# A change to a kernel

A Trainium2 kernel in raw Bass. Each change is traced through the code before it is run; then its result is given, and at the end why.

## The inputs

From the reference program:

~~~python
kernel_name = 'mk_flamingo_gated_d1_seqx_r8_a2ba96'
~~~

The reference program's inputs, by name, type and shape:

~~~text
x: float32 [4, 256, 256]
ctx_1024: float32 [4, 256, 128]
fside_BxSx2_0: float32 [4, 256, 2]
g_xattn: float32 [1]
g_ffn: float32 [1]
L0_xattn_Wq: float32 [256, 256]
L0_xattn_Wkv: float32 [128, 512]
L0_xattn_Wout: float32 [256, 256]
L0_xattn_bout: float32 [256]
L0_ffn_sw1: float32 [2, 256, 176]
L0_ffn_sb1: float32 [2, 176]
L0_ffn_sw2: float32 [2, 176, 256]
L0_ffn_sb2: float32 [2, 256]
L0_ffn_rw1: float32 [32, 256, 176]
L0_ffn_rb1: float32 [32, 176]
L0_ffn_rw2: float32 [32, 176, 256]
L0_ffn_rb2: float32 [32, 256]
L0_ffn_router_w: float32 [256, 32]
L0_ffn_router_b: float32 [32]
~~~

## The kernel

This version passes the check below. Parts that the changes do not touch are left out, as marked.

~~~python
from contextlib import ExitStack
import numpy as np
import concourse.bass as bass
from concourse import mybir
ALU = mybir.AluOpType
ACT = mybir.ActivationFunctionType
AX = mybir.AxisListType
F32 = mybir.dt.float32
F32R = mybir.dt.float32r
BF16 = mybir.dt.bfloat16
P = 128
WARM_UP, WARM_START = 14, 8
# ... lines 13 to 16 left out
):
    B, N, D = x.shape
    C = ctx.shape[2]
    HD = 8
    H = D // HD
    NT = B * N // P
    TB = N // P
    KD = D // P
    GH = 4
# ... lines 26 to 31 stand in the diff
    EPS = 1e-5
    NS, _, HID = sw1.shape
    NE = rw1.shape[0]
    TOPK = 6
    RT = NE * HID // P
    assert RT * P == NE * HID and HALF == BANK and C == P
# ... lines 38 to 43 stand in the diff
        def sb(name, shape, dt=F32, where=keep):
            return where.enter_context(nc.sbuf_tensor(name, shape, dt))
        def sem(name):
            return keep.enter_context(nc.semaphore(name))
        x_sb = sb("x_sb", [P, NT, D])
        gx = sb("gx", [P, 1])
        gf = sb("gf", [P, 1])
        ident = sb("ident", [P, P])
        ident_b = sb("ident_b", [P, P], BF16)
# ... lines 53 to 58 left out
        wout_sb = sb("wout_sb", [P, KD, D])
        bout_sb = sb("bout_sb", [P, D])
# ... lines 61 to 63 left out
        b1cols = sb("b1cols", [P, TILES])
        b1half = sb("b1half", [P, SHT])
        b2_sb = sb("b2_sb", [NE + NS, D])
        attn = sb("attn", [P, NT, D])
# ... lines 68 to 70 left out
        def sa(name, shape, dt=F32):
            return sb(name, shape, dt, early)
# ... lines 73 to 81 left out
        xn = sa("xn", [P, B, TB, D])
        xnT = sa("xnT", [P, B, TB, KD, P])
        ctxT = sa("ctxT", [P, NT, P])
        qk32 = [sa(f"qk32{i}", [P, 2, TB, D]) for i in range(2)]
        Qx = sa("Qx", [P, NT, H, HR], F32R)
        Kx = sa("Kx", [P, NT, H, HR], F32R)
# ... lines 88 to 98 stand in the diff
                  for v in probs]
        early.close()
        w1h = [sb(f"w1h{i}", [P, KD, P], F32R) for i in range(3)]
        w1l = [sb(f"w1l{i}", [P, KD, P], F32R) for i in range(3)]
        w2h = [sb(f"w2h{i}", [P, D], F32R) for i in range(3)]
        w2l = [sb(f"w2l{i}", [P, D], F32R) for i in range(3)]
        hot = sb("hot", [3 * NE, NE], BF16)
        owner = sb("owner", [3 * NE, RT * P], BF16)
# ... lines 107 to 112 left out
        xT32 = sb("xT32", [P, KD, TOK])
        xTh = sb("xTh", [P, KD, TOK], F32R)
        xTl = sb("xTl", [P, KD, TOK], F32R)
# ... lines 116 to 128 left out
        psum = keep.enter_context(nc.psum_tensor("psum", [P, 8, BANK], F32))
        banks = [psum[:, i, :] for i in range(8)]
        x_ld = [sem(f"x_ld{b}") for b in range(B)]
        w_ld = [sem(f"w_ld{c}") for c in range(2)]
        pos_ld, ctx_ld, wq_ld, wkv_ld, gate_ld, out_w_ld, bias_ld, b2_ld = (
            sem(n) for n in ("pos_ld", "ctx_ld", "wq_ld", "wkv_ld", "gate_ld", "out_w_ld", "bias_ld", "b2_ld"))
        ws_ld = sem("ws_ld")
# ... lines 136 to 142 stand in the diff
            sem(n) for n in ("ang_ok", "trig_ok", "xn_ok", "xT_mm", "xT_ok", "cT_mm", "cT_ok"))
        q_mm, kv_mm, rot_ok, qkv_read, hi_ok, lo_ok, v_ok = (
            sem(n) for n in ("q_mm", "kv_mm", "rot_ok", "qkv_read", "hi_ok", "lo_ok", "v_ok"))
        t_mm, t_ok, s_mm, s_max, mhi_ok, m_ok, t2_mm, q2_ok, st_mm, exp_ok, pv_mm, o_ok, ot_mm, rd_ok, norm_ok = (
# ... lines 147 to 169 stand in the diff
            return v.partition_broadcast(n)
        block = keep.enter_context(nc.Block())
        @block.sync
        def _(sp):
            for b in range(B):
                sp.dma_start(x_sb[:, TB * b:TB * b + TB, :], xf[:, TB * b:TB * b + TB, :]).then_inc(x_ld[b], 16)
            sp.dma_start(wq_sb[:, :, :], wq.rearrange("(k p) n -> p k n", p=P)).then_inc(wq_ld, 16)
            sp.dma_start(wkv_sb[:, :], wkv).then_inc(wkv_ld, 16)
            sp.dma_start(wout_sb[:, :, :], wout.rearrange("(k p) n -> p k n", p=P)).then_inc(out_w_ld, 16)
            sp.dma_start(rtw_sb[:, :, :], router_w.rearrange("(k p) n -> p k n", p=P)).then_inc(out_w_ld, 16)
            sp.dma_start(bout_sb[:, :], rows_to_partitions(bout, P)).then_inc(out_w_ld, 16)
            sp.dma_start(rtb_sb[:, :], rows_to_partitions(router_b, P)).then_inc(out_w_ld, 16)
            sp.dma_start(b2_sb[0:NE, :], rb2).then_inc(b2_ld, 16)
            sp.dma_start(b2_sb[NE:NE + NS, :], sb2).then_inc(b2_ld, 16)
            sp.wait_ge(b1_clear, 1)
            sp.dma_start(b1rows[0:RT, :], rb1.rearrange("e h -> (e h)").rearrange("(t p) -> t p", p=P)).then_inc(bias_ld, 16)
# ... lines 186 to 188 left out
            sp.dma_start(b1rows[SB_ROW + SFULL:TILES, 0:SREST],
                         sflat[SFULL * P:NS * HID].rearrange("(t p) -> t p", t=1)).then_inc(bias_ld, 16)
            sp.wait_ge(kd_clear, 1)
            for i in range(GROUPS):
                sp.wait_ge(t_ok, i + 1)
                if i >= 4:
                    sp.wait_ge(st_mm, 4 * (i - 3))
# ... lines 196 to 202 stand in the diff
            for c in range(2):
                e0, e1 = c * NE // 2, (c + 1) * NE // 2
                for k in range(KD):
                    sp.dma_start(w1d[:, k, e0:e1, :], w1v[:, k, e0:e1, :]).then_inc(w_ld[c], 16)
                t0, t1 = c * RT // 2, (c + 1) * RT // 2
                sp.dma_start(w2[:, t0:t1, :], w2v[:, t0:t1, :]).then_inc(w_ld[c], 16)
            for b in range(B):
                sp.wait_ge(res_ok, b + 1)
                sp.dma_start(of[:, TB * b:TB * b + TB, :], res[:, TB * b:TB * b + TB, :]).then_inc(stored, 16)
            sp.wait_ge(stored, 16 * B)
        @block.gpsimd
        def _(pool):
            steps = [0]
            def then(ins):
                steps[0] += 1
                ins.then_inc(pool_step, 1)
                pool.wait_ge(pool_step, steps[0])
            pool.memset(b1rows[:, :], 0.0).then_inc(b1_clear, 1)
            then(pool.memset(ident[:, :], 0.0))
            then(pool.affine_select(out=ident[:, :], in_=ident[:, :], compare_op=ALU.not_equal, fill=1.0,
                                    base=0, pattern=[[-1, P]], channel_multiplier=1))
            pool.tensor_copy(ident_b[:, :], ident[:, :]).then_inc(ident_ok, 1)
            pool.memset(Qx[:, :, :, R_MAX:HR].bitcast(F32), 0.0).then_inc(pads_ok, 1)
# ... lines 226 to 233 stand in the diff
                q32, k32 = (qk32[b % 2][:, n].rearrange("p t (h d) -> p t h d", d=HD) for n in range(2))
# ... lines 235 to 266 stand in the diff
                cols = slice(half * HALF, (half + 1) * HALF)
# ... lines 268 to 279 stand in the diff
                pool.wait_ge(w_ld[c], 16 * (KD + 1))
                with pool.Fori(c * RT // 4, (c + 1) * RT // 4) as it:
                    for j in range(2):
                        t = it * 2 + (SHT + j)
                        k = (SHT + j) % 2
                        r = it * 2 + j
                        src1 = w1[:, :, bass.ds(r * P, P)]
# ... lines 287 to 289 left out
                        pool.tensor_copy(w1h[k][:, :, :], src1).then_inc(ws_hi, 1)
                        pool.wait_ge(ws_hi, t * 2 + 1)
                        pool.nop().then_inc(pool_sync, 1)
                        pool.tensor_tensor(w1l[k][:, :, :], src1, w1h[k][:, :, :], ALU.subtract).then_inc(ws_ok, 1)
                        pool.wait_ge(y_mm, t - 1)
                        pool.nop().then_inc(pool_sync, 1)
                        pool.tensor_copy(w2h[k][:, :], src2).then_inc(ws_hi, 1)
                        pool.wait_ge(ws_hi, t * 2 + 2)
                        pool.nop().then_inc(pool_sync, 1)
                        pool.tensor_tensor(w2l[k][:, :], src2, w2h[k][:, :], ALU.subtract).then_inc(ws_ok, 1)
        @block.scalar
        def _(act):
            act.dma_start(pos_sb[:, :, :], pos.rearrange("b (t p) a -> p (b t) a", p=P)).then_inc(pos_ld, 16)
            act.dma_start(ctx_sb[:, :, :], ctx.rearrange("b (t p) c -> p (b t) c", p=P)).then_inc(ctx_ld, 16)
            act.dma_start(gx[:, :], rows_to_partitions(g_xattn, P)).then_inc(gate_ld, 16)
# ... lines 305 to 307 left out
            def square_root(n, tiles):
                act.wait_ge(veps_ok, n)
                act.activation(root[:, tiles], veps[:, tiles], ACT.Sqrt).then_inc(root_ok, 1)
            def evacuate(b):
                act.wait_ge(xT_mm, b + 1)
                act.activation(xnT[:, b], A_XT[b % 2].rearrange("p (t k q) -> p t k q", t=TB, k=KD), ACT.Copy).then_inc(xT_ok, 1)
            for c in range(2):
                act.wait_ge(cT_mm, c + 1)
                act.activation(ctxT[:, c * NT // 2:(c + 1) * NT // 2, :], A_CT[c].rearrange("p (t q) -> p t q", q=P),
                               ACT.Copy).then_inc(cT_ok, 1)
# ... lines 318 to 330 stand in the diff
                rows = slice(TB * b, TB * b + TB)
                q32, k32 = (qk32[b % 2][:, n].rearrange("p t (h d) -> p t h d", d=HD) for n in range(2))
                act.wait_ge(rot_ok, 2 * b + 1)
                act.activation(Kx[:, rows, :, 0:HD], k32, ACT.Copy).then_inc(hi_ok, 1)
                act.activation(Kx[:, rows, :, HD:2 * HD], k32, ACT.Copy)
                act.wait_ge(rot_ok, 2 * b + 2)
                act.activation(Qx[:, rows, :, 0:HD], q32, ACT.Copy).then_inc(hi_ok, 1)
                act.activation(Qx[:, rows, :, 2 * HD:3 * HD], q32, ACT.Copy).then_inc(qkv_read, 1)
# ... lines 339 to 342 left out
            for k in range(KD):
                act.dma_start(w1s[:, k, :].rearrange("p (e h) -> p e h", h=HID),
                              sw1.rearrange("e (k p) h -> p k e h", p=P)[:, k]).then_inc(ws_ld, 16)
            sflat2 = sw2.rearrange("e h n -> (e h) n")
            act.dma_start(w2s[:, 0:SFULL, :], sflat2[0:SFULL * P, :].rearrange("(t p) n -> p t n", p=P)).then_inc(ws_ld, 16)
            act.dma_start(w2s[0:SREST, SFULL, :], sflat2[SFULL * P:NS * HID, :]).then_inc(ws_ld, 16)
            for b in range(B):
# ... lines 350 to 355 left out
                if b == B - 2:
                    evacuate_t(1)
                    act.wait_ge(gate_ld, 32)
                    act.activation(gx[:, :], gx[:, :], ACT.Tanh).then_inc(act_step, 1)
                    act.activation(gf[:, :], gf[:, :], ACT.Tanh).then_inc(act_step, 1)
            def exponentials(g, n):
                kt, hp = n // 2, n % 2
                if n == 0 and g >= 2:
                    act.wait_ge(pv_mm, 2 * (g - 1))
                act.wait_ge(st_mm, 4 * g + n + 1)
                act.activation(probs[g % 2][:, kt, 2 * hp:2 * hp + 2, :],
                               ST_BANK[(4 * g + n) % 3][:, :].rearrange("p (h q) -> p h q", h=2),
# ... lines 368 to 395 stand in the diff
                    act.wait_ge(pj_mm, b - 1)
                act.activation(attnT[:, b % 2], C_AT.rearrange("p (t k q) -> p t k q", t=TB, k=KD), ACT.Copy).then_inc(aT_ok, 1)
# ... lines 398 to 404 stand in the diff
                cols = slice(TB * b * P, TB * (b + 1) * P)
                act.activation(xT32[:, :, cols].rearrange("p k (t q) -> p k t q", t=TB),
                               C_XT[b].rearrange("p (t k q) -> p k t q", t=TB, k=KD), ACT.Copy).then_inc(x2T_ok, 1)
            def second_rows_high(b):
                cols = slice(TB * b * P, TB * (b + 1) * P)
                act.wait_ge(x2T_ok, b + 1)
# ... lines 411 to 419 stand in the diff
            act.activation(lgT[:, :], C_RTT[:, 0:N], ACT.Copy).then_inc(lgT_ok, 1)
            second_rows_high(B - 1)
            act.wait_ge(sub_ok, 1)
            act.activation(pr[:, :, :], lg[:, :, :], ACT.Exp).then_inc(pexp_ok, 1)
            act.wait_ge(b1_ok, 2)
            def relu_static(u):
# ... lines 426 to 430 left out
                act.activation(hr[half][0:rows, :], H_BANK[half][0:rows, :], ACT.Relu,
                               bias=b1half[0:rows, t:t + 1], scale=1.0 / NS).then_inc(relu_ok, 1)
# ... lines 433 to 435 left out
                act.activation(hh[t % 2][0:rows, half * HALF:(half + 1) * HALF], hr[half][0:rows, :],
                               ACT.Copy).then_inc(hh_ok, 1)
            for u in range(2 * SHT):
                relu_static(u)
            for n, half in enumerate((1, 0)):
                act.wait_ge(gT_mm, n + 2)
                act.activation(gTf[:, half * HALF:(half + 1) * HALF], G_BANK[half][0:NE + NS, :],
                               ACT.Copy).then_inc(gTf_ok, 1)
            with act.Fori(0, RT // 2) as it:
                for j in range(2):
                    for half in range(2):
# ... lines 447 to 450 left out
                        act.activation(hr[half][:, :], H_BANK[half][:, :], ACT.Relu,
                                       bias=b1cols[:, bass.ds(it * 2 + j, 1)]).then_inc(relu_ok, 1)
# ... lines 453 to 456 left out
        def _(dve):
            steps = [0]
            def then(ins):
                steps[0] += 1
                ins.then_inc(dve_step, 1)
                dve.wait_ge(dve_step, steps[0])
# ... lines 463 to 487 left out
            def variances(first, n):
                rows = slice(first, first + n)
                for t in range(first, first + n):
                    ins = dve.bn_aggr(mv[:, t, :], stats[:, t, :])
                then(ins)
                dve.tensor_scalar(veps[:, rows], mv[:, rows, 1], EPS, None, ALU.add).then_inc(veps_ok, 1)
# ... lines 494 to 507 left out
            def multiply_turns(b, n, psum):
# ... lines 509 to 511 left out
                src = psum.rearrange("p t (h d) -> p t h d", d=HD)
                if b >= 2:
                    dve.wait_ge(rot_ok, 2 * (b - 1))
# ... lines 515 to 518 left out
            def add_turns(b, n):
# ... lines 520 to 526 left out
                dve.tensor_tensor(pairs[2][:, :, 1], pairs[0][:, :, 1], pairs[1][:, :, 0], ALU.add).then_inc(rot_ok, 1)
# ... lines 528 to 536 left out
            dve.tensor_copy(cos8[:, :, :, :], trig[:, 1].unsqueeze(3).to_broadcast([P, NT, 4, 2]))
            dve.tensor_copy(sin8[:, :, :, 0], trig[:, 0])
            then(dve.tensor_scalar(sin8[:, :, :, 1], trig[:, 0], -1.0, None, ALU.mult))
            for b in range(B):
                dve.wait_ge(v_ok, TB * (b + 1))
# ... lines 542 to 552 stand in the diff
                    dve.wait_ge(m_ok, i - 1)
                dve.wait_ge(s_mm, 4 * i + n + 1)
# ... lines 555 to 604 stand in the diff
            residual(B - 1)
# ... lines 606 to 611 stand in the diff
                                  C_RT[:, t * P:(t + 1) * P].rearrange("p (b e) -> p b e", b=B),
                                  rtb_sb[:, :].unsqueeze(1).to_broadcast([P, B, NE]), ALU.add).then_inc(lg_ok, 1)
            def per_expert(v):
                return v.unsqueeze(2).to_broadcast([P, NT, NE])
            dve.wait_ge(lg_ok, TB)
            then(dve.tensor_reduce(red[:, 0], lg[:, :, :], AX.X, ALU.max))
            dve.tensor_tensor(lg[:, :, :], lg[:, :, :], per_expert(red[:, 0]), ALU.subtract).then_inc(sub_ok, 1)
# ... lines 619 to 653 left out
            with dve.Fori(0, RT // 2) as it:
                for j in range(2):
                    for half in range(2):
# ... lines 657 to 659 left out
                        cols = slice(half * HALF, (half + 1) * HALF)
# ... lines 661 to 682 left out
        def _(pe):
# ... lines 684 to 704 left out
            def keys_values(b):
# ... lines 706 to 709 left out
                for t in range(TB):
                    pe.matmul(A_KV[b % 2][:, t, :], ctxT[:, TB * b + t, :], wkv_sb[:, :], start=True, stop=True).then_inc(kv_mm, 1)
            def queries(b):
# ... lines 713 to 720 left out
                ins.then_inc(q_mm, 1)
# ... lines 722 to 733 left out
            def transposes(i):
                b, g = i // NG, i % NG
                if g == 0:
                    pe.wait_ge(qkv_read, b + 1)
# ... lines 738 to 748 stand in the diff
                qt, hp = n // 2, n % 2
                if n == 0:
                    pe.wait_ge(kd_ld[i % 4], 64 * (i // 4 + 1))
                    pe.wait_ge(t_ok, i + 1)
                if 4 * i + n >= 2:
# ... lines 754 to 768 stand in the diff
                if n == 0:
                    pe.wait_ge(q2_ok, i + 1)
                if 4 * i + n >= 3:
                    pe.wait_ge(exp_ok, 4 * i + n - 2)
                for h in range(2):
                    ins = pe.matmul(ST_BANK[(4 * i + n) % 3][:, h * N:(h + 1) * N],
                                    Kd[i % 4][:, 2 * hp + h, kt * P:(kt + 1) * P], QT[i % 2][:, :], start=True, stop=True)
                ins.then_inc(st_mm, 1)
# ... lines 777 to 795 stand in the diff
            transposes(0)
            queries(3)
            pe.wait_ge(bias_ld, 48)
            pe.wait_ge(xT_ok, 4)
            pe.transpose(A_B1[:, 0:TILES], b1rows[:, :], ident[0:TILES, 0:TILES]).then_inc(b1_mm, 1)
            transposes(1)
# ... lines 802 to 818 stand in the diff
                        ins = pe.transpose(C_AT[:, n:n + P], attn[:, TB * b + t, k * P:(k + 1) * P], ident[:, :])
                ins.then_inc(aT_mm, 1)
# ... lines 821 to 833 stand in the diff
                new, shifted, weighted = i < GROUPS, 0 <= i - 1 < GROUPS, 0 <= i - 2 < GROUPS
                if new:
                    scores(i, 0)
                    scores(i, 1)
# ... lines 838 to 854 stand in the diff
                if new:
                    scores(i, 3)
                if weighted:
                    values(i - 2, 1)
# ... lines 859 to 869 stand in the diff
                pe.wait_ge(xn2_ok, TB * (b + 1))
                for t in range(TB):
                    for k in range(KD):
                        n = (t * KD + k) * P
                        ins = pe.transpose(C_XT[b][:, n:n + P], xn2[:, b, t, k * P:(k + 1) * P], ident[:, :])
                ins.then_inc(x2T_mm, 1)
            def router_scores(b):
                pe.wait_ge(x2T_ok, b + 1)
# ... lines 878 to 881 left out
            def hidden(t, k2, rows, halves=(0, 1), r=None):
                for half in halves:
                    u = t * 2 + half
                    if not isinstance(t, int) or t:
                        pe.wait_ge(relu_ok, u - 1)
                        pe.wait_ge(hl_ok, u - 1)
                    pe.wait_ge(ws_ok, t * 2 + 1)
                    cols = slice(half * HALF, (half + 1) * HALF)
# ... lines 890 to 899 stand in the diff
                    if r is not None:
                        if isinstance(r, int) and r == 0 and half == 0:
                            pe.wait_ge(gTf_ok, 2)
                        pe.matmul(G_BANK[half], owner[:, bass.ds(r * P, P)], gT3[:, cols],
                                  start=True, stop=True).then_inc(g_mm, 1)
            def result(t, k2, rows, halves=(0, 1), first=False, last=False):
                pe.wait_ge(ws_ok, t * 2 + 2)
                for half in halves:
                    pe.wait_ge(hl_ok, t * 2 + half + 1)
                    cols = slice(half * HALF, (half + 1) * HALF)
# ... lines 910 to 925 left out
            ins.then_inc(rt_mm, 1)
            hidden(0, 0, P, halves=(1,))
            pe.wait_ge(lg_ok, TB)
            for t in range(SHT - 1):
                hidden(t + 1, t + 1, P if t + 1 < SFULL else SREST)
                result(t, t, P, first=(t == 0)).then_inc(y_mm, 1)
# ... lines 932 to 936 left out
            for t in range(NT):
                ins = pe.transpose(G_BANK[0].bitcast(BF16)[0:3 * NE, t * P:(t + 1) * P],
                                   gparts[:, t].rearrange("p a e -> p (a e)"), ident_b[:, :])
            ins.then_inc(gT_mm, 1)
            gates_transposed(1)
# ... lines 942 to 948 stand in the diff
                for half in range(2):
                    pe.matmul(Y_BANK[2 * k + half], b2_sb[:, k * P:(k + 1) * P],
                              gTf[:, half * HALF:(half + 1) * HALF], start=False, stop=False, skip_group_check=True)
            with pe.Fori(0, RT // 2 - 1) as it:
                for j in range(2):
                    t = it * 2 + (SHT + j)
                    hidden(t + 1, (SHT + j + 1) % 2, P, r=it * 2 + (j + 1))
                    result(t, (SHT + j) % 2, P).then_inc(y_mm, 1)
            hidden(TILES - 1, (TILES - 1) % 2, P, r=RT - 1)
            for half in range(2):
                result(TILES - 2, (TILES - 2) % 2, P, halves=(half,))
                result(TILES - 1, (TILES - 1) % 2, P, halves=(half,), last=True).then_inc(y_done, 1)
# ... lines 961 to 990 left out
~~~

## The check

Each version is built for the chip and then run in the instruction-level simulator with its race detector on. The run must end, and the outputs must be finite and agree with the reference within bounds. A version can fail by a data race, a semaphore race, a deadlock, NaN or inf, wrong values, a read of memory that it has not written, or a refusal by the build. The simulator fills memory that was never written with NaN and refuses most reads of bytes that still belong to an earlier tile.

## Change 1, to the kernel above

~~~diff
--- before.py
+++ after.py
@@ -26,6 +26,8 @@
     HR = P // GH
     NG = H // GH
     GROUPS = B * NG
+    PAIRS = GROUPS // 2
+    SLOT = HR // 2
     TOK = B * N
     HALF = TOK // 2
     SCALE = float(1.0 / np.sqrt(np.float32(HD)))
@@ -38,6 +40,7 @@
     SFULL, SREST = divmod(NS * HID, P)
     SHT = SFULL + 1
     TILES = SHT + RT
+    OWNERS = 2
     SB_ROW = RT
     R_MAX = 3 * HD
     with ExitStack() as keep:
@@ -88,11 +91,13 @@
         Vx = sa("Vx", [P, NT, H, HR])
         QK = [sa(f"QK{i}", [P, 2, N], F32R) for i in range(4)]
         Kd = [sa(f"Kd{i}", [P, GH, N], F32R) for i in range(4)]
+        Mx = [sa(f"Mx{i}", [P, TB, GH, HR], BF16) for i in range(2)]
         QT = [sa(f"QT{i}", [P, N], F32R) for i in range(2)]
         nmax = [sa(f"nmax{i}", [P, TB, GH]) for i in range(2)]
         probs = [sa(f"probs{i}", [P, TB, GH, N]) for i in range(2)]
         oT = [sa(f"oT{i}", [P, N]) for i in range(2)]
-        rden = [sa(f"rden{i}", [P, TB, GH]) for i in range(2)]
+        rden = [sa(f"rden{i}", [P, TB, 2, GH]) for i in range(2)]
+        Vpairs = Vx[:, :, :, :].rearrange("p n (m s h) r -> p n m s h r", s=2, h=GH)
         attnT = Vx[:, 3].rearrange("p h r -> p (h r)").rearrange("p (b t k q) -> p b t k q", b=2, t=TB, k=KD)
         xn2 = Vx[:, 4:6].rearrange("p a h r -> p (a h r)").rearrange("p (b t d) -> p b t d", b=B, t=TB)
         turned = [v[:, :, :, :].rearrange("p t h n -> p (t h n)").rearrange("p (n s t c) -> p n s t c", n=2, s=2, t=TB)
@@ -136,7 +141,7 @@
         warm, turn_mul = sem("warm"), sem("turn_mul")
         lgT_mm, lgT_ok = sem("lgT_mm"), sem("lgT_ok")
         b1_clear, ident_ok, pads_ok, pool_step = sem("b1_clear"), sem("ident_ok"), sem("pads_ok"), sem("pool_step")
-        kd_clear, v_pads_ok = sem("kd_clear"), sem("v_pads_ok")
+        kd_clear, v_pads_ok, m_clear = sem("kd_clear"), sem("v_pads_ok"), sem("m_clear")
         dve_step, act_step = sem("dve_step"), sem("act_step")
         veps_ok, root_ok = sem("veps_ok"), sem("root_ok")
         ang_ok, trig_ok, xn_ok, xT_mm, xT_ok, cT_mm, cT_ok = (
@@ -147,23 +152,28 @@
             sem(n) for n in ("t_mm", "t_ok", "s_mm", "s_max", "mhi_ok", "m_ok", "t2_mm", "q2_ok",
                              "st_mm", "exp_ok", "pv_mm", "o_ok", "ot_mm", "rd_ok", "norm_ok"))
         kd_ld = [sem(f"kd_ld{i}") for i in range(4)]
-        aT_mm, aT_ok, pj_mm, xn2_ok, x2T_mm, x2T_ok, rt_mm, lg_ok, xl_ok, pj_ok, xb_ok = (
-            sem(n) for n in ("aT_mm", "aT_ok", "pj_mm", "xn2_ok", "x2T_mm", "x2T_ok", "rt_mm", "lg_ok", "xl_ok", "pj_ok", "xb_ok"))
+        aT_mm, aT_ok, pj_mm, xn2_ok, x2T_mm, x2T_ok, rt_mm, lg_ok, pj_ok, xb_ok = (
+            sem(n) for n in ("aT_mm", "aT_ok", "pj_mm", "xn2_ok", "x2T_mm", "x2T_ok", "rt_mm", "lg_ok", "pj_ok", "xb_ok"))
         b1_mm, b1_ok, sub_ok, pexp_ok, gates_ok, gparts_ok, gT_mm, gTf_ok, gT3_ok, owner_ok = (
             sem(n) for n in ("b1_mm", "b1_ok", "sub_ok", "pexp_ok", "gates_ok", "gparts_ok", "gT_mm", "gTf_ok", "gT3_ok", "owner_ok"))
         half_ok, ws_hi, ws_ok, h_mm, g_mm, relu_ok, hg_ok, hh_ok, hl_ok, y_mm, act_sync, pool_sync = (
             sem(n) for n in ("half_ok", "ws_hi", "ws_ok", "h_mm", "g_mm", "relu_ok", "hg_ok", "hh_ok", "hl_ok", "y_mm", "act_sync", "pool_sync"))
         y_done, yb_mm, res_ok, stored = (sem(n) for n in ("y_done", "yb_mm", "res_ok", "stored"))
         xh_ok = [sem(f"xh_ok{half}") for half in range(2)]
+        xl_ok = [sem(f"xl_ok{half}") for half in range(2)]
         yT_ok = [sem(f"yT_ok{half}") for half in range(2)]
         A_CT, A_XT, A_Q, A_B1 = banks[0:2], banks[6:8], banks[0:2], banks[7]
         A_KV = [psum[:, 2:4, :], psum[:, 4:6, :]]
         S_BANK, ST_BANK, O_BANK, T_BANK, T2_BANK = banks[0:2], banks[2:5], banks[5], banks[6], banks[7]
-        C_AT, C_PJ = T_BANK, [T_BANK, banks[0], banks[1], banks[0]]
+        T2_M = T2_BANK.bitcast(BF16)[:, 0:N]
+        C_AT, C_PJ = T_BANK, T_BANK
         C_XT, C_RTT, C_RT = [banks[2], banks[3], banks[7], T_BANK], banks[1], banks[2]
         Y_BANK = banks[0:4]
         H_BANK, G_BANK = banks[4:6], banks[6:8]
         E_BANK = banks[4:8]
+        ATTN_STEPS = [GROUPS - 5, GROUPS - 3, GROUPS - 2]
+        PROJ_STEPS = [GROUPS - 4, GROUPS - 2, GROUPS - 1]
+        RESIDUAL_STEPS = [GROUPS - 4, GROUPS - 2, GROUPS - 1]
         xf = x.rearrange("b (t p) d -> p (b t) d", p=P)
         of = out.rearrange("b (t p) d -> p (b t) d", p=P)
         def rows_to_partitions(v, n):
@@ -196,7 +206,7 @@
                 for j in range(GH):
                     sp.dma_start(Kd[i % 4][HR * j:HR * j + HR, j, :].bitcast(F32),
                                  QK[i % 4][HR * j:HR * j + HR, 1, :].bitcast(F32)).then_inc(kd_ld[i % 4], 16)
-            sp.wait_ge(norm_ok, GROUPS)
+            sp.wait_ge(norm_ok, PAIRS)
             w1v = rw1.rearrange("e (k p) h -> p k e h", p=P)
             w1d = w1[:, :, :].rearrange("p k (e h) -> p k e h", h=HID)
             w2v = rw2.rearrange("e h n -> (e h) n").rearrange("(t p) n -> p t n", p=P)
@@ -226,8 +236,14 @@
             for i in range(4):
                 last = pool.memset(Kd[i][:, :, :].bitcast(F32), 0.0)
             last.then_inc(kd_clear, 1)
-            pool.memset(Vx[:, :, :, HD + 1:HR], 0.0).then_inc(v_pads_ok, 1)
-            pool.memset(Vx[:, :, :, HD:HD + 1], 1.0).then_inc(v_pads_ok, 1)
+            pool.memset(Mx[0][:, :, :, :], 0.0)
+            pool.memset(Mx[1][:, :, :, :], 0.0).then_inc(m_clear, 1)
+            Vp = Vx[:, :, :, :].rearrange("p n (m s h) r -> p (n m) s h r", s=2, h=GH)
+            pool.memset(Vp[:, :, 0, :, HD:HD + 1], 1.0)
+            pool.memset(Vp[:, :, 0, :, HD + 1:HR], 0.0)
+            pool.memset(Vp[:, :, 1, :, 0:SLOT], 0.0)
+            pool.memset(Vp[:, :, 1, :, SLOT + HD:SLOT + HD + 1], 1.0)
+            pool.memset(Vp[:, :, 1, :, SLOT + HD + 1:HR], 0.0).then_inc(v_pads_ok, 1)
             for b in range(B):
                 pool.wait_ge(hi_ok, 2 * b + 1)
                 rows = slice(TB * b, TB * b + TB)
@@ -235,32 +251,52 @@
                 pool.tensor_tensor(Kx[:, rows, :, 2 * HD:3 * HD], k32, Kx[:, rows, :, 0:HD], ALU.subtract).then_inc(lo_ok, 1)
                 pool.wait_ge(hi_ok, 2 * b + 2)
                 pool.tensor_tensor(Qx[:, rows, :, HD:2 * HD], q32, Qx[:, rows, :, 0:HD], ALU.subtract).then_inc(lo_ok, 1)
-            pool.wait_ge(act_step, 2)
-            pool.wait_ge(out_w_ld, 64)
-            then(pool.tensor_scalar(bout_sb[:, :], bout_sb[:, :], gx[:, 0:1], None, ALU.mult))
-            pool.wait_ge(xn_ok, NT)
-            pool.tensor_tensor(x_sb[:, :, :], x_sb[:, :, :], bout_sb[:, :].unsqueeze(1).to_broadcast([P, NT, D]),
-                               ALU.add).then_inc(xb_ok, 1)
-            pool.wait_ge(q_mm, B)
-            pool.wait_ge(kv_mm, NT)
-            pool.wait_ge(rot_ok, 2 * B)
-            then(pool.memset(hot[:, :], 0.0))
-            for part in range(3):
-                then(pool.affine_select(out=hot[:, :], in_=hot[:, :], compare_op=ALU.not_equal, fill=1.0,
-                                        base=-NE * part, pattern=[[-1, NE]], channel_multiplier=1))
-            pool.tensor_copy(owner[:, :].rearrange("p (e h) -> p e h", h=HID),
-                             hot[:, :].unsqueeze(2).to_broadcast([3 * NE, NE, HID])).then_inc(owner_ok, 1)
-            pool.wait_ge(ws_ld, 16 * (KD + 2))
-            for t in range(SHT):
+            def maxima(g):
+                if g >= 2:
+                    pool.wait_ge(t2_mm, g - 1)
+                pool.wait_ge(s_max, 4 * g + 4)
+                pool.tensor_copy(Mx[g % 2][:, :, :, R_MAX], nmax[g % 2][:, :, :]).then_inc(mhi_ok, 1)
+                pool.wait_ge(mhi_ok, g + 1)
+                pool.tensor_tensor(Mx[g % 2][:, :, :, R_MAX + 1], nmax[g % 2][:, :, :], Mx[g % 2][:, :, :, R_MAX],
+                                   ALU.subtract).then_inc(m_ok, 1)
+            def residual_with_bias(n):
+                if n == 0:
+                    pool.wait_ge(act_step, 2)
+                    pool.wait_ge(out_w_ld, 64)
+                    then(pool.tensor_scalar(bout_sb[:, :], bout_sb[:, :], gx[:, 0:1], None, ALU.mult))
+                    pool.wait_ge(xn_ok, NT)
+                pool.tensor_tensor(x_sb[:, n, :], x_sb[:, n, :], bout_sb[:, :], ALU.add).then_inc(xb_ok, 1)
+            def owners(part):
+                if part == 0:
+                    pool.wait_ge(q_mm, B)
+                    pool.wait_ge(kv_mm, NT)
+                    pool.wait_ge(rot_ok, 2 * B)
+                    then(pool.memset(hot[:, :], 0.0))
+                    for n in range(3):
+                        then(pool.affine_select(out=hot[:, :], in_=hot[:, :], compare_op=ALU.not_equal, fill=1.0,
+                                                base=-NE * n, pattern=[[-1, NE]], channel_multiplier=1))
+                e = slice(part * OWNERS, (part + 1) * OWNERS)
+                pool.tensor_copy(owner[:, :].rearrange("p (e h) -> p e h", h=HID)[:, e, :],
+                                 hot[:, e].unsqueeze(2).to_broadcast([3 * NE, OWNERS, HID])).then_inc(owner_ok, 1)
+            def shared_weights(t):
+                if t == 0:
+                    pool.wait_ge(ws_ld, 16 * (KD + 2))
                 rows = P if t < SFULL else SREST
                 src1 = w1s[:, :, P * t:P * t + rows]
                 src2 = w2s[0:rows, t, :]
                 pool.tensor_copy(w1h[t][:, :, 0:rows], src1).then_inc(ws_hi, 1)
-                pool.wait_ge(ws_hi, 2 * t + 1)
-                pool.tensor_tensor(w1l[t][:, :, 0:rows], src1, w1h[t][:, :, 0:rows], ALU.subtract).then_inc(ws_ok, 1)
                 pool.tensor_copy(w2h[t][0:rows, :], src2).then_inc(ws_hi, 1)
                 pool.wait_ge(ws_hi, 2 * t + 2)
+                pool.tensor_tensor(w1l[t][:, :, 0:rows], src1, w1h[t][:, :, 0:rows], ALU.subtract).then_inc(ws_ok, 1)
                 pool.tensor_tensor(w2l[t][0:rows, :], src2, w2h[t][0:rows, :], ALU.subtract).then_inc(ws_ok, 1)
+            for g in range(GROUPS):
+                maxima(g)
+                if g < NT:
+                    residual_with_bias(g)
+                elif g < NT + NE // OWNERS:
+                    owners(g - NT)
+                elif g < NT + NE // OWNERS + SHT:
+                    shared_weights(g - NT - NE // OWNERS)
             def shared_low_part(u):
                 t, half = u // 2, u % 2
                 rows = P if t < SFULL else SREST
@@ -268,12 +304,13 @@
                 pool.wait_ge(hh_ok, u + 1)
                 pool.tensor_tensor(hl[t % 2][0:rows, cols], hr[half][0:rows, :], hh[t % 2][0:rows, cols],
                                    ALU.subtract).then_inc(hl_ok, 1)
-            pool.wait_ge(norm_ok, GROUPS)
+            pool.wait_ge(norm_ok, PAIRS)
             pool.memset(gates[:, :, NE:NE + NS], 1.0 / NS).then_inc(half_ok, 1)
             for b in range(B):
                 cols = slice(TB * b * P, TB * (b + 1) * P)
-                pool.wait_ge(xh_ok[b // (B // 2)], b % (B // 2) + 1)
-                pool.tensor_tensor(xTl[:, :, cols], xT32[:, :, cols], xTh[:, :, cols], ALU.subtract).then_inc(xl_ok, 1)
+                if b != 1:
+                    pool.wait_ge(xh_ok[b // (B // 2)], b % (B // 2) + 1)
+                    pool.tensor_tensor(xTl[:, :, cols], xT32[:, :, cols], xTh[:, :, cols], ALU.subtract).then_inc(xl_ok[b // (B // 2)], 1)
             for u in range(2 * SHT):
                 shared_low_part(u)
             for c in range(2):
@@ -318,13 +355,15 @@
             square_root(1, slice(0, NT))
             def read_values(b):
                 act.wait_ge(kv_mm, TB * (b + 1))
-                for t in range(TB):
-                    act.activation(Vx[:, TB * b + t, :, 0:HD], A_KV[b % 2][:, t, D:2 * D].rearrange("p (h d) -> p h d", d=HD),
+                for second in range(2):
+                    act.activation(Vpairs[:, TB * b:TB * b + TB, :, second, :, SLOT * second:SLOT * second + HD],
+                                   A_KV[b % 2][:, :, D:2 * D].rearrange("p t (m s h d) -> p t m s h d", s=2, h=GH, d=HD)[:, :, :, second],
                                    ACT.Copy).then_inc(v_ok, 1)
             def evacuate_t(i):
                 act.wait_ge(t_mm, i + 1)
                 if i >= 4:
                     act.wait_ge(s_mm, 4 * (i - 3))
+                    act.wait_ge(q2_ok, i - 3)
                     act.wait_ge(kd_ld[i % 4], 64 * (i // 4))
                 act.activation(QK[i % 4][:, :, :], T_BANK[:, :].rearrange("p (a n) -> p a n", a=2), ACT.Copy).then_inc(t_ok, 1)
             def high_parts(b):
@@ -368,28 +407,22 @@
                                ACT.Exp, scale=SCALE).then_inc(exp_ok, 1)
             def step(i):
                 g = i - 1
-                if 0 <= g < GROUPS:
-                    act.wait_ge(t2_mm, g + 1)
-                    if g >= 2:
-                        act.wait_ge(st_mm, 4 * (g - 1))
-                    act.activation(QT[g % 2][:, :], T2_BANK[:, 0:N], ACT.Copy).then_inc(q2_ok, 1)
                 if i + 2 < GROUPS:
                     evacuate_t(i + 2)
-                elif i < GROUPS:
-                    transposed_attention(i + 2 - GROUPS)
                 if 0 <= g < GROUPS:
                     exponentials(g, 0)
                     exponentials(g, 1)
-                if 0 <= i - 2 < GROUPS:
+                p = (i - 3) // 2
+                if i % 2 and 0 <= p < PAIRS:
                     act.wait_ge(pv_mm, 2 * (i - 1))
-                    if i - 2 >= 2:
-                        act.wait_ge(ot_mm, i - 3)
-                    act.activation(oT[i % 2][:, :], O_BANK[:, 0:N], ACT.Copy).then_inc(o_ok, 1)
+                    if p >= 2:
+                        act.wait_ge(ot_mm, p - 1)
+                    act.activation(oT[p % 2][:, :], O_BANK[:, 0:N], ACT.Copy).then_inc(o_ok, 1)
                 if 0 <= g < GROUPS:
                     exponentials(g, 2)
                     exponentials(g, 3)
-                if i == GROUPS:
-                    transposed_attention(2)
+                if i in ATTN_STEPS:
+                    transposed_attention(ATTN_STEPS.index(i))
             def transposed_attention(b):
                 act.wait_ge(aT_mm, b + 1)
                 if b >= 2:
@@ -398,7 +431,7 @@
             for i in range(GROUPS + 3):
                 step(i)
             square_root(2, slice(0, NT - TB))
-            act.wait_ge(norm_ok, GROUPS)
+            act.wait_ge(norm_ok, PAIRS)
             transposed_attention(B - 1)
             def second_rows(b):
                 act.wait_ge(x2T_mm, b + 1)
@@ -411,9 +444,9 @@
                 act.activation(xTh[:, :, cols], xT32[:, :, cols], ACT.Copy).then_inc(xh_ok[b // (B // 2)], 1)
             for b in range(B - 1):
                 second_rows(b)
+            square_root(3, slice(NT - TB, NT))
             second_rows_high(0)
             second_rows_high(1)
-            square_root(3, slice(NT - TB, NT))
             second_rows_high(2)
             second_rows(B - 1)
             act.wait_ge(lgT_mm, B)
@@ -542,11 +575,12 @@
                 multiply_turns(b, 1, A_KV[b % 2][:, :, 0:D])
                 dve.wait_ge(q_mm, b + 1)
                 multiply_turns(b, 0, A_Q[b % 2].rearrange("p (t n) -> p t n", t=TB))
+                if b == B - 1:
+                    dve.wait_ge(b1_mm, 1)
+                    dve.tensor_copy(b1cols[:, :], A_B1[:, 0:TILES]).then_inc(b1_ok, 1)
+                    dve.tensor_scalar(b1half[:, :], A_B1[:, SB_ROW:TILES], 1.0 / NS, None, ALU.mult).then_inc(b1_ok, 1)
                 add_turns(b, 1)
                 add_turns(b, 0)
-            dve.wait_ge(b1_mm, 1)
-            dve.tensor_copy(b1cols[:, :], A_B1[:, 0:TILES]).then_inc(b1_ok, 1)
-            dve.tensor_scalar(b1half[:, :], A_B1[:, SB_ROW:TILES], 1.0 / NS, None, ALU.mult).then_inc(b1_ok, 1)
             def row_max(i, n):
                 qt, hp = n // 2, n % 2
                 if n == 0 and i >= 2:
@@ -555,50 +589,52 @@
                 dve.tensor_reduce(nmax[i % 2][:, qt, 2 * hp:2 * hp + 2],
                                   S_BANK[n % 2][:, :].rearrange("p (h k) -> p h k", h=2),
                                   AX.X, ALU.max, negate=True).then_inc(s_max, 1)
-            def normalise(i):
-                b, g = i // NG, i % NG
-                o = T2_BANK[:, 0:TB * P].rearrange("p (t h c) -> p t h c", t=TB, h=GH)
-                if i >= 2:
-                    dve.wait_ge(norm_ok, i - 1)
-                dve.wait_ge(ot_mm, i + 1)
-                dve.reciprocal(rden[i % 2][:, :, :], o[:, :, :, HD]).then_inc(rd_ok, 1)
-                dve.wait_ge(rd_ok, i + 1)
-                dst = attn[:, TB * b:TB * b + TB, GH * HD * g:GH * HD * (g + 1)].rearrange("p t (h d) -> p t h d", d=HD)
-                dve.tensor_tensor(dst, o[:, :, :, 0:HD],
-                                  rden[i % 2][:, :, :].unsqueeze(3).to_broadcast([P, TB, GH, HD]),
-                                  ALU.mult).then_inc(norm_ok, 1)
+            def normalise(p):
+                b, g = p // (NG // 2), p % (NG // 2)
+                o = T2_BANK[:, 0:TB * P].rearrange("p (t h s c) -> p t s h c", t=TB, s=2, c=SLOT)
+                if p >= 2:
+                    dve.wait_ge(norm_ok, p - 1)
+                dve.wait_ge(ot_mm, p + 1)
+                dve.reciprocal(rden[p % 2][:, :, :, :], o[:, :, :, :, HD]).then_inc(rd_ok, 1)
+                dve.wait_ge(rd_ok, p + 1)
+                for second in range(2):
+                    first = GH * HD * (2 * g + second)
+                    dst = attn[:, TB * b:TB * b + TB, first:first + GH * HD].rearrange("p t (h d) -> p t h d", d=HD)
+                    ins = dve.tensor_tensor(dst, o[:, :, second, :, 0:HD],
+                                            rden[p % 2][:, :, second].unsqueeze(3).to_broadcast([P, TB, GH, HD]), ALU.mult)
+                ins.then_inc(norm_ok, 1)
+            def queries_with_max(g):
+                if g >= 2:
+                    dve.wait_ge(st_mm, 4 * (g - 1))
+                dve.wait_ge(t2_mm, g + 1)
+                dve.tensor_tensor(QT[g % 2][:, :], T2_M, QK[g % 4][:, 0, :], ALU.add).then_inc(q2_ok, 1)
             def residual(b):
                 rows = slice(TB * b, TB * b + TB)
+                if b == 0:
+                    dve.wait_ge(act_step, 2)
+                    dve.wait_ge(xb_ok, NT)
                 dve.wait_ge(pj_mm, b + 1)
-                dve.scalar_tensor_tensor(out=x_sb[:, rows, :], in0=C_PJ[b].rearrange("p (t n) -> p t n", t=TB),
+                dve.scalar_tensor_tensor(out=x_sb[:, rows, :], in0=C_PJ.rearrange("p (t n) -> p t n", t=TB),
                                          scalar=gx[:, 0:1], in1=x_sb[:, rows, :],
                                          op0=ALU.mult, op1=ALU.add).then_inc(pj_ok, 1)
                 dve.wait_ge(pj_ok, b + 1)
                 then(statistics(TB * b, TB))
             for i in range(GROUPS + 3):
-                if i == GROUPS:
-                    dve.wait_ge(act_step, 2)
-                    dve.wait_ge(xb_ok, 1)
-                if i == GROUPS + 2:
-                    residual(2)
-                    variances(0, NT - TB)
                 if i < GROUPS:
                     row_max(i, 0)
                     row_max(i, 1)
+                if 0 <= i - 1 < GROUPS:
+                    queries_with_max(i - 1)
+                if i < GROUPS:
                     row_max(i, 2)
-                if 0 <= i - 3:
-                    normalise(i - 3)
+                if i >= 4 and i % 2 == 0:
+                    normalise((i - 4) // 2)
                 if i < GROUPS:
                     row_max(i, 3)
-                    b, g = i // NG, i % NG
-                    dst = Qx[:, TB * b:TB * b + TB, GH * g:GH * g + GH, :]
-                    dve.wait_ge(s_max, 4 * i + 4)
-                    dve.tensor_copy(dst[:, :, :, R_MAX], nmax[i % 2][:, :, :]).then_inc(mhi_ok, 1)
-                    dve.wait_ge(mhi_ok, i + 1)
-                    dve.tensor_tensor(dst[:, :, :, R_MAX + 1], nmax[i % 2][:, :, :], dst[:, :, :, R_MAX],
-                                      ALU.subtract).then_inc(m_ok, 1)
-                elif i < GROUPS + 2:
-                    residual(i - GROUPS)
+                if i in RESIDUAL_STEPS:
+                    residual(RESIDUAL_STEPS.index(i))
+                if i == RESIDUAL_STEPS[-1]:
+                    variances(0, NT - TB)
             inverse_deviations(0, NT - TB)
             for b in range(B - 1):
                 normalise_rows(b, xn2[:, b], xn2_ok)
@@ -606,6 +642,9 @@
             variances(NT - TB, TB)
             inverse_deviations(NT - TB, TB)
             normalise_rows(B - 1, xn2[:, B - 1], xn2_ok)
+            cols = slice(TB * P, 2 * TB * P)
+            dve.wait_ge(xh_ok[0], 2)
+            dve.tensor_tensor(xTl[:, :, cols], xT32[:, :, cols], xTh[:, :, cols], ALU.subtract).then_inc(xl_ok[0], 1)
             dve.wait_ge(rt_mm, 1)
             for t in range(TB):
                 dve.tensor_tensor(lg[:, :, :].rearrange("p (b t) e -> p b t e", t=TB)[:, :, t],
@@ -738,11 +777,16 @@
                     pe.wait_ge(lo_ok, 2 * (b + 1))
                 if i:
                     pe.wait_ge(t_ok, i)
+                for b_done, step in enumerate(ATTN_STEPS):
+                    if i - 2 == step + 1:
+                        pe.wait_ge(aT_ok, b_done + 1)
+                for b_done, step in enumerate(PROJ_STEPS):
+                    if i - 2 == step + 1:
+                        pe.wait_ge(pj_ok, b_done + 1)
                 for a, src in enumerate((Qx, Kx)):
                     for t in range(TB):
                         n = (a * TB + t) * P
-                        ins = pe.transpose(T_BANK[:, n:n + P],
-                                           src[:, TB * b + t, GH * g:GH * g + GH, :].rearrange("p h r -> p (h r)").bitcast(F32),
+                        ins = pe.transpose(T_BANK[:, n:n + P], src[:, TB * b + t, GH * g:GH * g + GH, :].rearrange("p h r -> p (h r)").bitcast(F32),
                                            ident[:, :])
                 ins.then_inc(t_mm, 1)
             def scores(i, n):
@@ -754,15 +798,15 @@
                     pe.wait_ge(s_max, 4 * i + n - 1)
                 pe.matmul(S_BANK[n % 2], QK[i % 4][:, 0, qt * P:(qt + 1) * P], Kd[i % 4][:, 2 * hp:2 * hp + 2, :],
                           start=True, stop=True).then_inc(s_mm, 1)
-            def transposes_with_max(i):
-                b, g = i // NG, i % NG
+            def transposed_max(i):
                 pe.wait_ge(m_ok, i + 1)
-                if i >= 3:
-                    pe.wait_ge(norm_ok, i - 2)
+                if i >= 1:
+                    pe.wait_ge(q2_ok, i)
+                if i >= 4:
+                    pe.wait_ge(norm_ok, (i - 2) // 2)
                 for t in range(TB):
-                    ins = pe.transpose(T2_BANK[:, t * P:(t + 1) * P],
-                                       Qx[:, TB * b + t, GH * g:GH * g + GH, :].rearrange("p h r -> p (h r)").bitcast(F32),
-                                       ident[:, :])
+                    ins = pe.transpose(T2_M[:, t * P:(t + 1) * P], Mx[i % 2][:, t].rearrange("p h r -> p (h r)"),
+                                       ident_b[:, :])
                 ins.then_inc(t2_mm, 1)
             def shifted_scores(i, n):
                 kt, hp = n // 2, n % 2
@@ -777,19 +821,21 @@
             def values(i, kt):
                 b, g = i // NG, i % NG
                 pe.wait_ge(exp_ok, 4 * i + 2 * (kt + 1))
-                if kt == 0 and i:
-                    pe.wait_ge(o_ok, i)
+                second = i % 2
+                if kt == 0 and not second and i:
+                    pe.wait_ge(o_ok, i // 2)
                 for h in range(GH):
-                    ins = pe.matmul(O_BANK[HR * h:HR * h + HR, 0:N], Vx[:, TB * b + kt, GH * g + h, :],
-                                    probs[i % 2][:, kt, h, :], start=(kt == 0), stop=(kt == TB - 1))
+                    ins = pe.matmul(O_BANK[HR * h:HR * h + HR, 0:N], Vx[:, TB * b + kt, GH * g + h, :], probs[i % 2][:, kt, h, :],
+                                    start=(kt == 0 and not second), stop=(kt == TB - 1 and bool(second)),
+                                    skip_group_check=True)
                 ins.then_inc(pv_mm, 1)
-            def outputs(i):
-                pe.wait_ge(o_ok, i + 1)
-                pe.wait_ge(q2_ok, min(i + 3, GROUPS))
-                if i:
-                    pe.wait_ge(norm_ok, i)
+            def outputs(p):
+                pe.wait_ge(o_ok, p + 1)
+                pe.wait_ge(q2_ok, min(2 * p + 4, GROUPS))
+                if p:
+                    pe.wait_ge(norm_ok, p)
                 for t in range(TB):
-                    ins = pe.transpose(T2_BANK[:, t * P:(t + 1) * P], oT[i % 2][:, t * P:(t + 1) * P], ident[:, :])
+                    ins = pe.transpose(T2_BANK[:, t * P:(t + 1) * P], oT[p % 2][:, t * P:(t + 1) * P], ident[:, :])
                 ins.then_inc(ot_mm, 1)
             pe.wait_ge(pads_ok, 2)
             pe.wait_ge(xT_ok, 3)
@@ -802,17 +848,16 @@
             pe.wait_ge(turn_mul, 2 * (B - 1))
             pe.wait_ge(v_ok, TB * (B - 1))
             keep_warm(WARM_START, A_KV[0][:, 0], 2)
-            pe.wait_ge(v_pads_ok, 2)
+            pe.wait_ge(v_pads_ok, 1)
+            pe.wait_ge(m_clear, 1)
             pe.wait_ge(turn_mul, 2 * B)
             pe.wait_ge(v_ok, NT)
             pe.wait_ge(b1_ok, 2)
             def attention_transposed(b):
-                pe.wait_ge(norm_ok, NG * (b + 1))
-                pe.wait_ge(t_ok, GROUPS)
+                pe.wait_ge(norm_ok, NG // 2 * (b + 1))
+                pe.wait_ge(t_ok, min(ATTN_STEPS[b] + 3, GROUPS) if b < B - 1 else GROUPS)
                 if b:
-                    pe.wait_ge(aT_ok, b)
-                if b >= 2:
-                    pe.wait_ge(pj_ok, 1)
+                    pe.wait_ge(pj_ok, b)
                 for t in range(TB):
                     for k in range(KD):
                         n = (t * KD + k) * P
@@ -821,13 +866,11 @@
             def output_projection(b):
                 pe.wait_ge(out_w_ld, 64)
                 pe.wait_ge(aT_ok, b + 1)
-                if b:
-                    pe.wait_ge(s_max, 4 * GROUPS)
-                if b == B - 1:
-                    pe.wait_ge(pj_ok, b - 1)
+                if b < B - 1:
+                    pe.wait_ge(t_ok, min(PROJ_STEPS[b] + 3, GROUPS))
                 for t in range(TB):
                     for k in range(KD):
-                        ins = pe.matmul(C_PJ[b][:, t * D:(t + 1) * D], attnT[:, b % 2, t, k, :], wout_sb[:, k, :],
+                        ins = pe.matmul(C_PJ[:, t * D:(t + 1) * D], attnT[:, b % 2, t, k, :], wout_sb[:, k, :],
                                         start=(k == 0), stop=(k == KD - 1))
                 ins.then_inc(pj_mm, 1)
             for i in range(GROUPS + 3):
@@ -838,17 +881,13 @@
                 if weighted:
                     values(i - 2, 0)
                 if shifted:
-                    transposes_with_max(i - 1)
+                    transposed_max(i - 1)
                 if i + 2 < GROUPS:
                     transposes(i + 2)
-                elif new:
-                    attention_transposed(i + 2 - GROUPS)
-                elif i - GROUPS < 2:
-                    output_projection(i - GROUPS + 1)
                 if new:
                     scores(i, 2)
-                if i >= 3:
-                    outputs(i - 3)
+                if i >= 4 and i % 2 == 0:
+                    outputs((i - 4) // 2)
                 if shifted:
                     shifted_scores(i - 1, 0)
                     shifted_scores(i - 1, 1)
@@ -859,11 +898,10 @@
                 if shifted:
                     shifted_scores(i - 1, 2)
                     shifted_scores(i - 1, 3)
-                if i == GROUPS - 1:
-                    pe.wait_ge(aT_ok, 2)
-                    output_projection(0)
-                if i == GROUPS:
-                    attention_transposed(2)
+                if i in ATTN_STEPS:
+                    attention_transposed(ATTN_STEPS.index(i))
+                if i in PROJ_STEPS:
+                    output_projection(PROJ_STEPS.index(i))
             attention_transposed(B - 1)
             output_projection(B - 1)
             def second_rows_transposed(b):
@@ -890,10 +928,7 @@
                     parts = [(w, v, k) for w, v in ((w1h, xTh), (w1l, xTh), (w1h, xTl)) for k in range(KD)]
                     for n, (w, v, k) in enumerate(parts):
                         if isinstance(t, int) and t == 0 and n in (0, 2 * KD):
-                            if n:
-                                pe.wait_ge(xl_ok, B // 2 * (half + 1))
-                            else:
-                                pe.wait_ge(xh_ok[half], B // 2)
+                            pe.wait_ge((xl_ok if n else xh_ok)[half], B // 2)
                         ins = pe.matmul(H_BANK[half][0:rows, :], w[k2][:, k, 0:rows], v[:, k, cols],
                                         start=(n == 0), stop=(n == len(parts) - 1))
                     ins.then_inc(h_mm, 1)
@@ -942,7 +977,7 @@
             result(SHT - 1, SHT - 1, SREST).then_inc(y_mm, 1)
             pe.wait_ge(gT3_ok, 1)
             gates_transposed(0)
-            pe.wait_ge(owner_ok, 1)
+            pe.wait_ge(owner_ok, NE // OWNERS)
             hidden(SHT, SHT % 2, P, r=0)
             pe.wait_ge(b2_ld, 32)
             for k in range(KD):
~~~

### Trace

1. Hunks in order.
- Constants PAIRS, SLOT, OWNERS; buffers Mx (bf16) and rden widened; the view Vpairs.
- Semaphores: m_clear added, xl_ok becomes a list of two.
- PSUM: T2_M is a bf16 view of T2_BANK, and C_PJ becomes T_BANK alone. New lists ATTN_STEPS, PROJ_STEPS, RESIDUAL_STEPS.
- sync: the norm_ok wait becomes PAIRS.
- gpsimd: Mx and Vx pad memsets; maxima, residual_with_bias, owners and shared_weights spread over groups; the low part for b=1 is dropped.
- scalar: read_values by `second`, evacuate_t gains a q2_ok wait, QT copy removed, O_BANK read once per pair, transposed_attention moved to ATTN_STEPS, square_root(3) earlier.
- vector: b1 copies moved, normalise per pair, queries_with_max added, residual moved, xTl for b=1 added.
- tensor: waits in transposes, transposed_max, values accumulating over a pair, outputs per pair, attention_transposed and output_projection moved, owner_ok and xl_ok waits.

2. Sizes. `HALF == BANK` and a 2 KiB fp32 bank give HALF = 512 and TOK = 1024. A_XT[b] as (t k q) fills one bank, so TB*KD = 4. A_KV holds 2D columns per t in one bank, which fits D = 256, KD = 2, TB = 2, N = 256, B = 4, NT = 8. Then H = 32, NG = 8, GROUPS = 32, PAIRS = 16, SLOT = 16.
Lists: ATTN_STEPS = [27, 29, 30], PROJ_STEPS = RESIDUAL_STEPS = [28, 30, 31].

3. Vx. For s=0 the memsets cover columns 8 and 9:32; for s=1 they cover 0:16, 24 and 25:32. ACT writes 0:8 and 16:24. All 32 columns are covered. Per b, v_ok rises by 2 = TB, so the old counts hold. The ACT pattern is t, m, h, d, four free dims, within the 4-D layout that the Trainium skill's SBUF page gives an operand. PE waits `v_pads_ok, 1` on the last of the memsets. Closed.

4. Mx. Pool writes column 24 (high) and column 25 (low) after s_max 4g+4. Reuse at g>=2 waits t2_mm g-1, which is transposed_max(g-2). nmax reuse is held by row_max's wait `m_ok, i - 1`. The rest of Mx is zeroed earlier on Pool, and PE waits m_clear. The PE transpose writes bf16 to T2_M in even, unit-step runs, so each element lands at its own address. Vector adds one PSUM input and one SBUF input into QT, which is legal. Rounding in the max shifts every score of a row equally and leaves the softmax unchanged. Closed.

5. T2_BANK. Can outputs(p) overlap transposed_max? At PE step 4, transposed_max(3) is issued, then outputs(0) waits q2_ok min(4, 32) = 4, meaning group 3 has been read. transposed_max(4) at step 5 waits norm_ok 1, so pair 0 has been read. Middle: transposed_max(17) waits norm_ok 7, and the last outputs before it, at step 16, is p=6. End: outputs(15) at step 34 waits norm_ok 15. Closed by `pe.wait_ge(norm_ok, (i - 2) // 2)`.

6. O_BANK. Groups 0 and 1 accumulate in one pair: start only for group 0, kt 0, stop for group 1, kt 1. Each head has its own 32-partition quadrant, so its start clears only that quadrant. ACT step 3 waits pv_mm 4, and step 33 waits 64. values(2, 0) waits o_ok 1. oT reuse waits ot_mm p-1. Closed.

7. QK reuse. evacuate_t(i) waits q2_ok i-3, which is queries_with_max(i-4), issued on Vector at step i-3, while ACT calls evacuate_t(i) at step i-2. No cycle. Closed.

8. Pool's extra jobs between maxima. residual_with_bias(0) waits act_step 2, raised by ACT before its steps; owners waits on setup counts; shared_weights waits on DMAs that ACT issued earlier. None of them waits on a later group, so m_ok keeps advancing. DVE's residual(0) at step 28 waits xb_ok 8, raised by groups 0..7. Closed.

9. T_BANK near the end, first use. PE step 27 ends with attention_transposed(0): norm_ok 4, t_ok min(30, 32) = 30. ACT step 27 runs evacuate_t(29), making t_ok 30, then transposed_attention(0), making aT_ok 1. PE step 28: transposes(30) waits aT_ok 1, and output_projection(0) waits t_ok 31, which ACT step 28 supplies; pj_mm = 1. DVE step 28 ends with residual(0), so pj_ok = 1. PE step 29: transposes(31) waits pj_ok 1, met. attention_transposed(1) waits norm_ok 8, t_ok 32 and `pe.wait_ge(pj_ok, b)` = 1, all met. ACT step 29 gives aT_ok 2.

10. PE step 30. Both lists contain 30, and the loop body ends
`if i in ATTN_STEPS: attention_transposed(ATTN_STEPS.index(i))`
`if i in PROJ_STEPS: output_projection(PROJ_STEPS.index(i))`.
The first call is attention_transposed(2), the second output_projection(1). attention_transposed(2) runs `if b: pe.wait_ge(pj_ok, b)`, a wait for pj_ok >= 2. Who raises pj_ok to 2? The printed increment is in residual, one per call. residual(0) made it 1; residual(1) is at DVE step 30 and starts with `dve.wait_ge(pj_mm, b + 1)`, pj_mm >= 2. pj_mm is raised by output_projection, whose second call is output_projection(1), behind the blocked wait in PE's own stream.
Cycle: PE wait pj_ok 2 → DVE residual(1) → pj_mm 2 → PE output_projection(1), later in the stream.

11. Can another path break it? The sequencer reads instructions in order, and the only reordering that the Trainium skill's TensorE page allows is an LDWEIGHTS pulled ahead of in-flight matmuls; it does not lift a semaphore wait over later work. ACT step 30 goes to transposed_attention(2), which waits aT_mm 3, also behind the block. The removed code waited only `pj_ok, 1` for b >= 2 and had C_PJ[1] in another bank, so the new count comes from the single T_BANK. The cycle follows from list indices 2 and 1 meeting at GROUPS-2, whatever GROUPS is.

12. Remaining places. xl_ok[0] gets one increment from Pool and one from Vector, and PE waits for both (2), so order does not matter. The b1 copies on Vector at b=3 wait b1_mm, whose transpose follows queries(3) on PE and does not wait on add_turns(3). attnT uses Vx[:, 3], last read by group 15 at step 17, well before step 27. Mx adds 1 KiB per partition and rden 64 bytes; the space total cannot be formed here, since allocations are left out.

13. Weighing. No race, illegal operand or unwritten read was found in the printed lines before step 30. The wait in step 10 can be met on no schedule. The forecast is that the run stops at step 30 with PE, Vector and then the rest waiting for ever.

Verdict before the run: it deadlocks (chance of passing: 3 in 100).

### Result

The version deadlocked.

~~~text
DeadlockException: Deadlock detected!
simulate(): machine quiescent with 28 timeline(s) still parked — deadlock:
  core 0 I-1241: parked on SemWait { wait: SyncWait { sync_type: semaphore, id: 163, ant_name: Some("aT_mm"), wait_mode: sem_ge_imm, wait_value: Some(3), wait_reg: None }, receive_overhead_ns: 4 }
  core 0 I-1968: parked on SemWait { wait: SyncWait { sync_type: semaphore, id: 165, ant_name: Some("pj_mm"), wait_mode: sem_ge_imm, wait_value: Some(2), wait_reg: None }, receive_overhead_ns: 7 }
  core 0 I-258: parked on SemWait { wait: SyncWait { sync_type: semaphore, id: 158, ant_name: Some("norm_ok"), wait_mode: sem_ge_imm, wait_value: Some(16), wait_reg: None }, receive_overhead_ns: 0 }
  core 0 I-3726: parked on SemWait { wait: SyncWait { sync_type: semaphore, id: 171, ant_name: Some("pj_ok"), wait_mode: sem_ge_imm, wait_value: Some(2), wait_reg: None }, receive_overhead_ns: 29 }
[cut]
~~~

## Trying a fix

Steps 10 and 11 found this cycle: PE is parked on `pj_ok` 2 and Vector on `pj_mm` 2; ACT on `aT_mm` 3 and the wait for `norm_ok` 16 are followers, and the list is cut. The repair must issue output_projection(1) before attention_transposed(2); swapping the two calls serves every shared step.

~~~diff
--- before.py
+++ after.py
@@ -899,8 +899,8 @@
                     shifted_scores(i - 1, 2)
                     shifted_scores(i - 1, 3)
+                if i in PROJ_STEPS:
+                    output_projection(PROJ_STEPS.index(i))
                 if i in ATTN_STEPS:
                     attention_transposed(ATTN_STEPS.index(i))
-                if i in PROJ_STEPS:
-                    output_projection(PROJ_STEPS.index(i))
             attention_transposed(B - 1)
             output_projection(B - 1)
~~~

At step 30 output_projection(1) needs `aT_ok` 2 and `t_ok` 32, both supplied by ACT step 29. It raises `pj_mm` to 2, residual(1) raises `pj_ok` to 2, and attention_transposed(2) follows. T_BANK is then read before each rewrite; steps 27 to 29 and 31 keep their order. No count or buffer changes. The risk is a fault after step 30, such as an address overlap in left-out lines or a numerical miss in the new maxima. Chance of passing: 83 in 100.

The patched version passed the check.

The run confirms that the swapped calls break the cycle and that the rest of the change passes; it was not run on a chip. The patch cures the fault: every wait of the change stays, and none is added. Given up is issuing attention_transposed(2) before output_projection(1), which the kept wait `pe.wait_ge(pj_ok, b)` rules out. The "must" of the try holds with that wait kept; the single T_BANK alone asks only that each result be read before the next one is written. The two lists share step 30 alone, so they show no other place to mend.

## Why change 1 failed

Rule, from the code: a queue cannot pass a wait whose increment depends on its own later instruction. Before the change, projection 1 was issued in the middle of step GROUPS and attention 2 at the end of that step, and projection 1 had `banks[0]`, so the smaller count was enough. A chip would hang too, since the Trainium skill's hang page names unsatisfiable semaphore waits as a cause.

The trace in hindsight. The forecast of a deadlock was right, and step 10 decided it. Step 9's counts hold on recounting. The patched version contains the Vx, Mx, O_BANK and T2_BANK changes of steps 3 to 6 unchanged, so its pass settles those together, for the simulator only. Step 12 left the space total open because allocations are left out; the build and run of the patched version settle it.

To carry over. When calls are moved within a queue or a wait count grows, lay out each queue's calls in order, above all at a step that two lists share, and check that no wait needs an increment that depends on a call issued later in the same queue.
